# A change to a kernel

A Trainium2 kernel in Tile for eight cores. Each change is traced through the code before it is run; then its result is given, and at the end why.

## The inputs

From the reference program:

~~~python
kernel_name = 'mk_seq_postln_d1_jaxref_r4_0397bf'
~~~

The reference program's inputs, by name, type and shape, before any split over the cores:

~~~text
L0_attn_x: bfloat16 [4, 2048, 256]
L0_attn_Wq: bfloat16 [256, 256]
L0_attn_bq: bfloat16 [256]
L0_attn_Wk: bfloat16 [256, 256]
L0_attn_bk: bfloat16 [256]
L0_attn_Wv: bfloat16 [256, 256]
L0_attn_bv: bfloat16 [256]
L0_attn_Wo: bfloat16 [256, 256]
L0_attn_bo: bfloat16 [256]
L0_ffn_mosa_router_w: bfloat16 [256, 8]
L0_ffn_mosa_wqkv: bfloat16 [256, 8, 192]
L0_ffn_mosa_wo: bfloat16 [512, 256]
L0_ffn_dense_wqkv: bfloat16 [256, 8, 192]
L0_ffn_dense_wo: bfloat16 [512, 256]
~~~

## The kernel

This version passes the check below. Parts that the changes do not touch are left out, as marked.

~~~python
import numpy as np
import ml_dtypes
from concourse import bass, mybir
from concourse.libnrt import PhysicalAddress, get_dma_mask_from_physical, logical_to_physical_core_id
from concourse.kernels.custom_comms.operand import DstId, remote_transfer
F32 = mybir.dt.float32
F32R = mybir.dt.float32r
BF = mybir.dt.bfloat16
ACT = mybir.ActivationFunctionType
OP = mybir.AluOpType
# ... lines 11 to 16 stand in the diff
        "L0_attn_x": (("core_a", "core_b"), None, None),
        "L0_ffn_mosa_wqkv": (None, "hbm", None),
        "L0_ffn_mosa_wo": ("hbm", None),
        "L0_ffn_dense_wqkv": (None, "hbm", None),
        "L0_ffn_dense_wo": ("hbm", None),
    }
def _attn_tables():
    inv = (1.0 / np.power(np.float32(10000.0), np.arange(0, 16, 2, dtype=np.float32) / np.float32(16))).astype(np.float32)
    ang = np.arange(T, dtype=np.float32)[:, None] * inv[None, :]
    c, s = np.cos(ang).astype(np.float32), np.sin(ang).astype(np.float32)
    C = np.zeros((128, T), np.float32)
    S = np.zeros((128, T), np.float32)
# ... lines 29 to 34 left out
def _rot_tables():
    inv = np.power(np.float32(10000.0), -np.arange(16, dtype=np.float32) / np.float32(16)).astype(np.float32)
    ang = np.arange(T, dtype=np.float32)[:, None] * inv[None, :]
    c, s = np.cos(ang).astype(np.float32), np.sin(ang).astype(np.float32)
    return np.concatenate([c, c], 1), np.concatenate([-s, s], 1)
def _sel():
    m = np.zeros((128, 4, 128), np.float32)
    for gg in range(2):
# ... lines 43 to 47 left out
class Consts:
    def __init__(self, nc):
        t = lambda name, a: nc.inline_tensor(np.ascontiguousarray(a), name=name)
        C, S = _attn_tables()
        self.C, self.S = t("ropeC", C), t("ropeS", S)
        self.sel = t("sel", _sel().astype(BF16))
        self.ident = t("ident", np.eye(128).astype(BF16))
        self.ident32 = t("ident32", np.eye(128, dtype=np.float32))
        kone = np.zeros((128, 1), np.float32)
        kone[16::32] = 1
        self.kone = t("kone", kone)
        c, s = _rot_tables()
        dC, dS = np.ones((128, T), np.float32), np.zeros((128, T), np.float32)
        for h in range(2):
            dC[64 * h:64 * h + 32], dS[64 * h:64 * h + 32] = c.T, s.T
        self.dC, self.dS = t("dC", dC.astype(BF16)), t("dS", dS.astype(BF16))
        aux = np.zeros((T, 100), np.float32)
        aux[:, 0:32], aux[:, 64:96] = c, s
        self.aux = t("aux", aux.reshape(16, 128, 100).transpose(1, 0, 2).astype(BF16))
        k, q = np.arange(128)[:, None], np.arange(128)[None, :]
        self.tri = t("tri", (q >= k).astype(BF16))
        self.stri = t("stri", (k < q).astype(BF16))
        nm = np.zeros((128, 384), np.float32)
        nm[:, 0:128] = np.where(q <= k, 0, -1e30)
        nm[:, 256:384] = nm[:, 0:128]
        self.negm = t("negm", nm)
        self.iota = t("iota", np.tile(np.arange(256, dtype=np.float32), (128, 1)).astype(BF16))
        off = np.zeros((128, 9, 7), np.float32)
        for i in range(9):
            off[:, i, :] = (np.arange(7) + 1) * (2.0 / 8 ** (i + 1))
        self.off = t("off", off)
        ug = np.zeros((128, 4), np.float32)
        for h in range(4):
            ug[96 + h, h] = 1
        self.ug = t("ug", ug.astype(BF16))
def p2p(tc, dst, moves, expect, width):
    with tc.collective(replica_groups=ALL, shared_outs=[dst[:]], sems=2) as cc:
        passed = cc.remote_sem_update_broadcast(cc.sems[1]).ins
        for arm in tc.SwitchCoreId([mybir.EngineType.Pool], n=256):
# ... lines 87 to 89 left out
            for src, to, r in moves(rank):
# ... lines 91 to 97 left out
                tr.append(remote_transfer(dst_ids=[DstId(rid=pa.rid, pnc=pa.pnc)], dma_engine_mask=mask, remote_sem=cc.sems[0].sem, src=src, dst=to))
            cc.remote_dma_fused(tr)
            if expect(rank):
                cc.wait_inc(cc.sems[0], expect(rank), acquire=[dst[:]])
        cc.wait_inc(cc.sems[1], passed.remote_sem_inc(), acquire=[dst[:]])
# ... lines 103 to 114 left out
def mosa_topk(tc, K, P2, sp, pm, xg, ident, srt, half):
# ... lines 116 to 118 left out
    key = P2.tile([128, 4, 16], F32, name="mkey")
# ... lines 120 to 132 left out
    pw = pm.tile([128, 4], F32, name="pw", tag="m")
# ... lines 134 to 143 left out
    for i in range(9):
# ... lines 145 to 148 left out
        cs = sp.tile([128, 28], F32, name="cs")
# ... lines 150 to 174 left out
    pp = pm.tile([128, 8, 16], F32, name="ppre", tag="m")
# ... lines 176 to 179 left out
    need = sp.tile([128, 4, 1], F32, name="need")
# ... lines 181 to 187 left out
    pr = pm.tile([128, 4, 16], F32, name="prank", tag="m")
# ... lines 189 to 191 left out
    aux = P2.tile([128, 16, 100], BF, name="aux")
# ... lines 193 to 202 left out
def mosa_head(tc, K, P2, sp, pm, h, cn, Xn, key, aux, wm, wmA, ident, AVg, ST):
# ... lines 204 to 206 left out
        nc.vector.tensor_scalar(out=S[:, t, :], in0=cn["iota"][:], scalar1=key[:, h, t:t + 1], scalar2=None, op0=OP.is_equal)
# ... lines 208 to 230 left out
    qk = sp.tile([64, 2, 256], BF, name="mqk")
# ... lines 232 to 245 left out
        nc.tensor.matmul(pg[:, j:j + 1], ag[:, 128 * j:128 * j + 128], cn["ug"][0:100, h:h + 1], start=True, stop=True, skip_group_check=True)
# ... lines 247 to 253 left out
    nc.vector.tensor_tensor(out=sm[:], in0=ps[:], in1=cn["negm"][:], op=OP.add)
# ... lines 255 to 257 left out
    nc.vector.tensor_scalar(out=mx[:], in0=mx[:], scalar1=-0.125, scalar2=None, op0=OP.mult)
    yield
    Pm = sp.tile([128, 384], BF, name="mP", bufs=1)
    sums = sp.tile([128, 2], F32, name="msum")
    nc.scalar.activation(Pm[:, 0:128], sm[:, 0:128], ACT.Exp, scale=0.125, bias=mx[:, 0:1], accum_out=sums[:, 0:1])
    nc.scalar.activation(Pm[:, 128:384], sm[:, 128:384], ACT.Exp, scale=0.125, bias=mx[:, 1:2], accum_out=sums[:, 1:2])
    yield
    pt = pm.tile([128, 384], BF, name="ppt", tag="m")
    for i in range(3):
        nc.tensor.transpose(pt[:, 128 * i:128 * i + 128], Pm[:, 128 * i:128 * i + 128], ident[:])
    PT = sp.tile([128, 384], BF, name="mPT", bufs=1)
    nc.vector.tensor_copy(PT[:], pt[:])
    f = sp.tile([128, 2, 1], F32, name="mf")
    nc.vector.reciprocal(f[:, :, 0], sums[:])
    nc.vector.tensor_tensor(out=f[:, :, 0], in0=f[:, :, 0], in1=gt[:], op=OP.mult)
    yield
    pav = pm.tile([128, 2, 64], F32, name="pav", tag="m")
    nc.tensor.matmul(pav[:, 0, :], PT[:, 0:128], V[:, 0, :], start=True, stop=True, skip_group_check=True)
    nc.tensor.matmul(pav[:, 1, :], PT[:, 128:256], V[:, 0, :], start=True, stop=False, skip_group_check=True)
    nc.tensor.matmul(pav[:, 1, :], PT[:, 256:384], V[:, 1, :], start=False, stop=True, skip_group_check=True)
    nc.vector.tensor_tensor(out=AVg[h][:], in0=pav[:], in1=f[:].broadcast_to([128, 2, 64]), op=OP.mult)
    yield
    for j in range(2):
        for t4 in range(4):
# ... lines 282 to 289 stand in the diff
        nc = tc.nc
        self.ident = G.tile([128, 128], BF, name="ident")
        self.ident32 = G.tile([128, 128], F32, name="ident32")
        self.woP = po.tile([128, 4, 256], F32R, name="woP", bufs=1)
        self.bcb = po.tile([128, 256], F32, name="bcb", bufs=1)
        self.wr32 = po.tile([128, 2, 8], F32, name="wr32", bufs=1)
        self.xo = po.tile([128, 8, 256], BF, name="xo", bufs=1)
        self.xr = pe.tile([128, 8, 256], BF, name="xr")
        self.sel = pe.tile([128, 512], BF, name="sel")
        self.Ct = pe.tile([128, T], F32, name="Ct")
        self.St = pe.tile([128, T], F32, name="St")
        self.wn = {k: pe.tile([128, 2, 256], BF, name="wn" + k) for k in "qkvo"}
        self.bn = {k: pe.tile([128, 2], BF, name="bn" + k) for k in "qkv"}
        self.bo = pe.tile([1, 256], BF, name="bo")
        self.kon = pe.tile([128, 1], F32, name="kon")
# ... lines 305 to 311 stand in the diff
        self.Ka = [pl.tile([128, T], F32R, name=f"Ka{g}") for g in range(4)]
        self.Qa = [pl.tile([128, 1024], F32R, name=f"Qa{g}") for g in range(4)]
        self.Vc = pl.tile([128, 16, 256], F32R, name="Vc")
        self.NZ = 4
        self.Vz = [pl.tile([128, 4, 4, 128], F32R, name=f"Vz{i}") for i in range(self.NZ)]
        self.On, self.accs, self.built = {}, {}, 0
        self.load(half)
    def load(self, half):
        nc, I, K = self.nc, self.I, self.K
        gblk = [half, half + 2, 1 - half, 3 - half]
        xsrc = I["L0_attn_x"].rearrange("a (n p) c -> (a p) n c", p=128)
        def load_x(lb):
            d = self.xo if lb < 2 else self.xr
            nc.sync.dma_start(out=d[:, 4 * (lb % 2):4 * (lb % 2) + 4, :], in_=xsrc[:, bass.ds(gblk[lb] * 4, 4), :])
        def load_tab(lb):
            nc.sync.dma_start(out=self.Ct[:, 512 * lb:512 * lb + 512], in_=K.C[:, bass.ds(gblk[lb] * 512, 512)])
            nc.sync.dma_start(out=self.St[:, 512 * lb:512 * lb + 512], in_=K.S[:, bass.ds(gblk[lb] * 512, 512)])
        def load_w(e, k):
            e.dma_start(out=self.wn[k][:], in_=I["L0_attn_W" + k].rearrange("(a p) c -> p a c", p=128))
        def load_b(e, k):
            e.dma_start(out=self.bn[k][:], in_=I["L0_attn_b" + k].rearrange("(a p) -> p a", p=128))
        nc.scalar.dma_start(out=self.sel[:], in_=K.sel[:])
        load_w(nc.scalar, "k")
        nc.sync.dma_start(out=self.ident[:], in_=K.ident[:])
# ... lines 336 to 338 left out
        nc.scalar.dma_start(out=self.kon[:], in_=K.kone[:])
        load_tab(0)
        load_b(nc.scalar, "q")
        load_w(nc.scalar, "v")
        for lb in range(1, 4):
            load_x(lb)
        for lb in range(1, 4):
            load_tab(lb)
        load_w(nc.sync, "o")
        load_b(nc.sync, "v")
# ... lines 349 to 358 stand in the diff
            nc.vector.tensor_copy(self.xT[c][:, 512 * lb:512 * lb + 512], pt[:])
# ... lines 360 to 369 stand in the diff
                nc.tensor.matmul(pb[:, oh, s:s + 1], self.sel[:, 128 * s:128 * s + 128], self.bn[k][:, oh:oh + 1], start=True, stop=True, skip_group_check=True)
        nc.vector.tensor_copy(self.bias[k][:], pb[:])
# ... lines 372 to 464 stand in the diff
        nc, po = self.nc, self.po
        a = self.accs.pop((qb, g))
        aT = po.tile([128, 16, 32], F32, name="aT", bufs=1)
        nc.vector.transpose(aT[:].rearrange("p b d -> p (b d)"), a[:])
        rc = po.tile([128, 16, 1], F32, name="rc", bufs=1)
        nc.vector.reciprocal(rc[:], aT[:, :, 16:17])
        nT = po.tile([128, 16, 32], F32R, name="nT", bufs=1)
        nc.vector.tensor_tensor(out=nT[:], in0=aT[:], in1=rc[:].broadcast_to([128, 16, 32]), op=OP.mult)
# ... lines 473 to 481 stand in the diff
        for c, us in enumerate(ch):
            s = sc.pop(c)
            n = len(us)
            P = self.pP.tile([128, 3, 512], F32R, name="P")
            nc.scalar.activation(P[:, 0:n, :], s[:, 0:n, :], ACT.Exp, scale=0.25)
            if c + 2 < len(ch):
                sc[c + 2] = self.qk(ch[c + 2])
            for i, (qb, g, kt, j) in enumerate(us):
# ... lines 490 to 503 stand in the diff
            yield
        r = po.tile([128, 4, 256], F32, name="r", bufs=1)
        for q2 in range(2):
            y = pm.tile([128, 2, 256], F32, name="py", tag=tag)
            for i in range(2):
                for g in range(4):
                    nc.tensor.matmul(y[:, i, :], self.On[(qb, g)][:, 128 * (2 * q2 + i):128 * (2 * q2 + i) + 128], self.woP[:, g, :], start=(g == 0), stop=(g == 3), skip_group_check=True)
# ... lines 511 to 513 left out
            nc.vector.tensor_tensor(out=h, in0=y[:], in1=self.xo[:, 4 * qb + 2 * q2:4 * qb + 2 * q2 + 2, :], op=OP.add)
            nc.gpsimd.tensor_tensor(out=h, in0=h, in1=self.bcb[:].rearrange("p (o c) -> p o c", o=1).broadcast_to([128, 2, 256]), op=OP.add)
            yield
        for g in range(4):
            self.On.pop((qb, g))
        xf = r
        norm4(nc, po, self.K.mh, [xf[:, t, :] for t in range(4)], [r[:, t, :] for t in range(4)])
# ... lines 521 to 524 left out
        for q2 in range(2):
            pt = pm.tile([128, 512], F32, name="pxt", tag=tag)
            for i in range(2):
                for c in range(2):
                    nc.tensor.transpose(pt[:, 256 * i + 128 * c:256 * i + 128 * c + 128], xf[:, 2 * q2 + i, 128 * c:128 * c + 128], self.ident32[:])
            xt = po.tile([128, 512], F32, name="xt", bufs=1)
            nc.vector.tensor_copy(xt[:], pt[:])
            yield
            ps = pm.tile([128, 2, 8], F32, name="prs", tag=tag)
            for i in range(2):
                for c in range(2):
                    nc.tensor.matmul(ps[:, i, :], xt[:, 256 * i + 128 * c:256 * i + 128 * c + 128], self.wr32[:, c, :], start=(c == 0), stop=(c == 1), skip_group_check=True)
            nc.vector.tensor_copy(mine[:, 2 * q2:2 * q2 + 2, 128:136], ps[:])
            yield
        def moves(rank):
            s = rank % 2
            d = XN[qb][:, 4 * s:4 * s + 4, :]
            return [(mine[:], d, rank), (mine[:], d, rank ^ 1)]
        p2p(self.tc, XN[qb], moves, lambda rank: 16, 8)
        yield
class Phase2:
    def __init__(self, tc, I, K, half, G, pA, XN):
        self.tc, self.nc, self.I, self.K, self.half, self.XN = tc, tc.nc, I, K, half, XN
        nc = tc.nc
# ... lines 549 to 555 stand in the diff
        self.Va = [pA.tile([128, 8, 4, 4, 32], BF, name="Va0")]
# ... lines 557 to 569 stand in the diff
        self.nc.gpsimd.memset(va[:].bitcast(F32), 0.0)
        self.nc.gpsimd.memset(va[:, :, :, :, 16:17], 1.0)
    def xn(self, t):
        b = t // 4
        return self.XN[b // 2][:].bitcast(BF)[:, 4 * (b % 2) + t % 4, 0:256]
    def proj_steps(self, b, pm, tag, tp):
        nc = self.nc
        for c in range(2):
            p = pm.tile([128, 512], BF, name="pxt2", tag=tag)
            for i in range(4):
                nc.tensor.transpose(p[:, 128 * i:128 * i + 128], self.xn(4 * b + i)[:, 128 * c:128 * c + 128], self.ident[:])
            nc.vector.tensor_copy(self.XT[c][:, 512 * b:512 * b + 512], p[:])
            yield
# ... lines 583 to 599 stand in the diff
            for c in range(2):
# ... lines 601 to 612 stand in the diff
        nc.sync.dma_start(out=self.wm[:], in_=I["L0_ffn_mosa_wqkv"].rearrange("(a p) n d -> p a n d", p=128))
# ... lines 614 to 620 stand in the diff
        for c in range(2):
            for x in range(2):
                srm = self.wm[:, c, :, 64 * x:64 * x + 64]
                nc.gpsimd.tensor_copy(self.wmA[:, c, x, :, 0:64], srm)
# ... lines 625 to 634 stand in the diff
        for h in range(2):
            self.nc.tensor.matmul(s[:, h, 128 * d:512], self.KT[pr][64 * h:64 * h + 64, 128 * kt:128 * kt + 128], self.QT[pr][64 * h:64 * h + 64, 512 * qb + 128 * d:512 * qb + 512], start=True, stop=True)
        return s
    def fin(self, sp, qb, pr):
        nc = self.nc
        for h in range(2):
            a = self.accs.pop((qb, pr, h))
            aT = sp.tile([128, 16, 32], F32, name="aT2", bufs=1)
            nc.vector.transpose(aT[:].rearrange("p b d -> p (b d)"), a[:])
            rc = sp.tile([128, 16, 1], F32, name="rc2")
            nc.vector.reciprocal(rc[:], aT[:, :, 16:17])
# ... lines 646 to 652 stand in the diff
        sc = {0: self.qk(*ch[0]), 1: self.qk(*ch[1])}
# ... lines 654 to 660 stand in the diff
            for h in range(2):
                if kt >= 4 * qb:
                    nc.gpsimd.tensor_tensor(out=P[:, h, 128 * d:128 * d + 128], in0=P[:, h, 128 * d:128 * d + 128], in1=self.cn["tri"][:], op=OP.mult)
                if kt == 0:
                    self.accs[(qb, pr, h)] = pacc.tile([128, 512], F32, name=f"acc{h}")
                nc.tensor.matmul(self.accs[(qb, pr, h)][:, 128 * d:512], self.Va[kt // 8][:, kt % 8, 2 * pr + h].rearrange("p j d -> p (j d)"), P[:, h, 128 * d:512], start=(kt == 0), stop=(kt == 4 * qb + 3), skip_group_check=True)
            if kt == 4 * qb + 3:
# ... lines 668 to 688 stand in the diff
        part = pF.tile([128, 2, nq, 2, 256], BF, name=f"part{qbs[0]}", tag="part")
        for n, qb in enumerate(qbs):
            for q2 in range(2):
                p = pm.tile([128, 2, 256], F32, name="po", tag="m")
                for i in range(2):
                    t = 4 * qb + 2 * q2 + i
                    sl = slice(128 * t, 128 * t + 128)
                    for h in range(4):
                        nc.tensor.matmul(p[:, i, :], self.On[:, h, sl], self.wod[:, h, :], start=(h == 0), stop=False, skip_group_check=True)
                    for pr in range(2):
                        nc.tensor.matmul(p[:, i, :], self.Z[:, pr, sl], self.wom[:, pr, :], start=False, stop=(pr == 1), skip_group_check=True)
                    nc.vector.scalar_tensor_tensor(out=part[:, q2, n, i, :], in0=self.xn(t), scalar=0.5, in1=p[:, i, :], op0=OP.mult, op1=OP.add)
                yield
        rx = pF.tile([128, 2, nq, 2, 256], BF, name=f"rx{qbs[0]}", tag="rx")
        flat = lambda a: a.rearrange("p n i c -> p (n i c)")
        def moves(rank):
            s = rank % 2
            return [(flat(part[:, s]), flat(rx[:, s]), rank), (flat(part[:, 1 - s]), flat(rx[:, s]), rank ^ 1)]
        p2p(tc, rx, moves, lambda rank: 16, 8)
        yield
        r = pF.tile([128, nq * 2, 256], F32, name=f"fr{qbs[0]}", tag="fr")
        nc.vector.tensor_tensor(out=r[:], in0=rx[:, 0].rearrange("p n i c -> p (n i) c"), in1=rx[:, 1].rearrange("p n i c -> p (n i) c"), op=OP.add)
        o = pF.tile([128, nq * 2, 256], BF, name=f"fo{qbs[0]}", tag="fo")
        for k in range(0, nq * 2, 2):
            norm4(nc, sp, self.K.mh, [o[:, k + i, :] for i in range(2)], [r[:, k + i, :] for i in range(2)])
            yield
        ro = RO[qbs[0]]
        p2p(tc, ro, lambda rank: [(o[:].rearrange("p k c -> p (k c)"), ro[rank], 0)], lambda rank: 64 if rank == 0 else 0, 8)
        for n, qb in enumerate(qbs):
            for s in range(2):
                for i in range(2):
                    dst = out.rearrange("b (q s i p) c -> q s i b p c", q=4, s=2, i=2)[qb, s, i]
                    src = ro[:].rearrange("(b s) p (k c) -> s k b p c", s=2, c=256)[s, 2 * n + i]
                    nc.sync.dma_start(out=dst, in_=src)
        yield
def kernel(tc, ins, outs):
    nc = tc.nc
    K = Consts(nc)
    half = nc.sync.snap(nc.sync.partition_id() % 2)
    RO = {0: nc.dram_tensor("ro0", [8, 128, 1024], BF), 2: nc.dram_tensor("ro2", [8, 128, 512], BF), 3: nc.dram_tensor("ro3", [8, 128, 512], BF)}
    def chain(*gs):
        for g in gs:
            yield from g
    with tc.sbuf_pool(name="glob", bufs=1) as G:
        K.mh = G.tile([128, 4], F32, name="mhalf")
        nc.vector.memset(K.mh[:], -0.5)
        XN = [G.tile([128, 8, 136], F32, name=f"XN{i}") for i in range(2)]
        post = tc.sbuf_pool(name="post", bufs=2)
        po = post.__enter__()
        long = tc.sbuf_pool(name="long", bufs=1)
        pl = long.__enter__()
        pPc = tc.sbuf_pool(name="pP", bufs=3)
        pP = pPc.__enter__()
        early = tc.sbuf_pool(name="early", bufs=1, side="right")
        pe = early.__enter__()
        tmp = tc.sbuf_pool(name="tmp", bufs=2, side="right")
        tp = tmp.__enter__()
        A = Attn1(tc, ins, K, half, G, po, pl, pe, tp, pP)
        with tc.psum_pool(name="setup", bufs=8) as pp:
            A.setup(pp)
        ctx = {}
        def swap():
            tmp.__exit__(None, None, None)
# ... lines 752 to 787 stand in the diff
~~~

## The check

Each version is built for the chip and then run in the instruction-level simulator with its race detector on. The run must end, and the outputs must be finite and agree with the reference within bounds. A version can fail by a data race, a semaphore race, a deadlock, NaN or inf, wrong values, a read of memory that it has not written, or a refusal by the build. The simulator fills memory that was never written with NaN and refuses most reads of bytes that still belong to an earlier tile. Tile gives a tile its slot at its first write; tiles of one tag take their slots in the order in which the code first writes them, while other ready work may be reordered; a deadlock over slots is found when the kernel is built. The race detector takes semaphore waits and drains, with what follows from them, as order. Queue order serves between TensorE's matmuls and transposes, except in the row-tile case below; on another engine it does not order a compute instruction's write after an earlier compute instruction's read, whatever the distance. It also counts as data races, when nothing orders them, two engines on one PSUM bank and 32-partition quadrant, reads included; two matmuls from different row tiles of one tiling mode into one bank and quadrant; and two Pool instructions in which different Q7 cores both read or both write the same 16 partitions, the cores being counted from each operand's start partition. A wait on an engine's compute instruction covers its earlier compute instructions. Most reads of SBUF or PSUM bytes last written under another tensor's name are refused, padding included.

## Change 1, to the kernel above

~~~diff
--- before.py
+++ after.py
@@ -11,6 +11,8 @@
 AX = mybir.AxisListType
 T = 2048
 ALL = [list(range(8))]
+SWAP8 = [(i + 8) % 16 if i < 16 else i for i in range(32)]
+SWAP16 = [(i + 16) % 32 for i in range(32)]
 BF16 = ml_dtypes.bfloat16
 def input_shard_spec():
     return {
@@ -282,8 +284,32 @@
             p = pm.tile([128, 512], BF, name="pst", tag="m")
             for i in range(4):
                 nc.tensor.transpose(p[:, 128 * i:128 * i + 128], S[:, 4 * t4 + i, 128 * j:128 * j + 128], ident[:])
-            nc.vector.tensor_copy(ST[0][:, j, 512 * t4:512 * t4 + 512], p[:])
-            yield
+            nc.scalar.copy(ST[h % 2][:, j, 512 * t4:512 * t4 + 512], p[:])
+            yield
+def par(*gs):
+    gs = list(gs)
+    while gs:
+        for g in list(gs):
+            try:
+                next(g)
+                yield
+            except StopIteration:
+                gs.remove(g)
+class Fill:
+    def __init__(self, items):
+        self.items, self.done = list(items), set()
+    def step(self):
+        while self.items:
+            try:
+                next(self.items[0][1])
+                return
+            except StopIteration:
+                self.done.add(self.items.pop(0)[0])
+    def need(self, key):
+        while self.items and key not in self.done:
+            for _ in self.items[0][1]:
+                pass
+            self.done.add(self.items.pop(0)[0])
 class Attn1:
     def __init__(self, tc, I, K, half, G, po, pl, pe, tp, pP):
         self.tc, self.nc, self.I, self.K, self.po, self.tp, self.pP = tc, tc.nc, I, K, po, tp, pP
@@ -305,7 +331,7 @@
         self.wrt = pe.tile([128, 2, 8], BF, name="wrt")
         self.ones1 = pe.tile([1, 128], BF, name="ones1")
         self.xT = [pe.tile([128, T], BF, name=f"xT{c}") for c in range(2)]
-        self.wT = {k: pe.tile([128, 2, 2, 512], BF, name="wT" + k) for k in "qk"}
+        self.wT = {k: pe.tile([128, 2, 2, 256], BF, name="wT" + k) for k in "qk"}
         self.wvT = pe.tile([128, 2, 256], BF, name="wvT")
         self.woT = pe.tile([128, 2, 256], BF, name="woT")
         self.bias = {k: pe.tile([128, 2, 4], F32, name="bias" + k) for k in "qk"}
@@ -349,10 +375,10 @@
         nc.sync.dma_start(out=self.bo[:], in_=I["L0_attn_bo"].rearrange("(a c) -> a c", a=1))
         nc.sync.dma_start(out=self.ident32[:], in_=K.ident32[:])
         nc.sync.dma_start(out=self.wrt[:], in_=I["L0_ffn_mosa_router_w"].rearrange("(a p) n -> p a n", p=128))
-    def transposes_x(self, pp, lb):
+    def transposes_x(self, pp, lb, cs=(0, 1)):
         nc = self.nc
         x = self.xo if lb < 2 else self.xr
-        for c in range(2):
+        for c in cs:
             pt = pp.tile([128, 512], BF, name="ptr", tag="a")
             for i in range(4):
                 nc.tensor.transpose(pt[:, 128 * i:128 * i + 128], x[:, 4 * (lb % 2) + i, 128 * c:128 * c + 128], self.ident[:])
@@ -360,10 +386,10 @@
     def arr_w(self, pp, k):
         nc = self.nc
         for oh in range(2):
+            pt = pp.tile([128, 2, 256], F32, name="pw", tag="a")
             for c in range(2):
-                pt = pp.tile([128, 512], F32, name="pw", tag="a")
-                nc.tensor.matmul(pt[:], self.wn[k][:, oh, 128 * c:128 * c + 128], self.sel[:], start=True, stop=True)
-                nc.scalar.copy(self.wT[k][:, c, oh, :], pt[:])
+                nc.tensor.matmul(pt[:, c, :], self.wn[k][:, oh, 128 * c:128 * c + 128], self.sel[:, 0:256], start=True, stop=True, skip_group_check=True)
+            nc.scalar.copy(self.wT[k][:, oh], pt[:])
         pb = pp.tile([128, 2, 4], F32, name="pb", tag="a")
         for oh in range(2):
             for s in range(4):
@@ -372,93 +398,103 @@
         if k == "k":
             for oh in range(2):
                 nc.vector.tensor_tensor(out=self.bias[k][:, oh, 0:2], in0=self.bias[k][:, oh, 0:2], in1=self.kon[:, 0:1].broadcast_to([128, 2]), op=OP.add)
-    def tr_w(self, pp, k, dst):
+    def tr_w(self, pp, k, dst, eng=None):
         nc = self.nc
         pt = pp.tile([128, 2, 256], BF, name="pwt", tag="a")
         for oh in range(2):
             for c in range(2):
                 nc.tensor.transpose(pt[:, c, 128 * oh:128 * oh + 128], self.wn[k][:, oh, 128 * c:128 * c + 128], self.ident[:])
-        nc.scalar.copy(dst[:], pt[:])
+        (eng or nc.scalar.copy)(dst[:], pt[:])
     def rope_steps(self, pp, k, g, lb):
         nc = self.nc
         oh, gg = g // 2, g % 2
         sl = slice(512 * lb, 512 * lb + 512)
-        ts = []
-        for s in range(2):
-            p = pp.tile([128, 512], F32, name=f"prope{s}", tag="a")
-            o = (2 * s + gg) * 128
-            nc.tensor.matmul(p[:], self.wT[k][:, 0, oh, o:o + 128], self.xT[0][:, sl], start=True, stop=False)
-            yield
-            nc.tensor.matmul(p[:], self.wT[k][:, 1, oh, o:o + 128], self.xT[1][:, sl], start=False, stop=True)
-            t = self.tp.tile([128, 512], F32, name=f"t{s}")
-            nc.vector.scalar_tensor_tensor(out=t[:], in0=p[:], scalar=self.bias[k][:, oh, 2 * s + gg:2 * s + gg + 1], in1=(self.St if s else self.Ct)[:, sl], op0=OP.add, op1=OP.mult)
-            ts.append(t)
-            if s == 0:
+        p = pp.tile([128, 512], F32, name="prope", tag="a")
+        for c in range(2):
+            nc.tensor.matmul(p[:], self.wT[k][:, oh, c, 128 * gg:128 * gg + 128], self.xT[c][:, sl], start=(c == 0), stop=(c == 1))
+            if c == 0:
                 yield
+        ts = [self.tp.tile([128, 512], F32, name=f"t{s}") for s in range(2)]
+        nc.vector.scalar_tensor_tensor(out=ts[0][:], in0=p[:], scalar=self.bias[k][:, oh, gg:gg + 1], in1=self.Ct[:, sl], op0=OP.add, op1=OP.mult)
+        nc.vector.stream_shuffle(ts[1][:], p[:], SWAP8)
+        nc.vector.scalar_tensor_tensor(out=ts[1][:], in0=ts[1][:], scalar=self.bias[k][:, oh, 2 + gg:3 + gg], in1=self.St[:, sl], op0=OP.add, op1=OP.mult)
         dst = self.Ka if k == "k" else self.Qa
         nc.gpsimd.tensor_tensor(out=dst[g][:, sl], in0=ts[0][:], in1=ts[1][:], op=OP.add)
         yield
     def rope(self, *a):
         for _ in self.rope_steps(*a):
             pass
-    def vproj(self, pp, lp):
+    def vproj(self, pp, lp, eng):
         nc = self.nc
         p = pp.tile([128, 2, 256], F32, name="pv", tag="a")
         for i in range(2):
             lt = 2 * lp + i
             for c in range(2):
                 nc.tensor.matmul(p[:, i, :], self.xT[c][:, 128 * lt:128 * lt + 128], self.wvT[:, c, :], start=(c == 0), stop=(c == 1), skip_group_check=True)
-        nc.scalar.copy(self.Vc[:, 2 * lp:2 * lp + 2, :], p[:])
+        eng(self.Vc[:, 2 * lp:2 * lp + 2, :], p[:])
     def build_vz(self, n):
         g, k4 = (n // 4) % 4, n % 4
         for j in range(4):
             self.nc.gpsimd.tensor_copy(self.Vz[n % self.NZ][:, :, j, 32 * j:32 * j + 16], self.Vc[:, 4 * k4:4 * k4 + 4, 64 * g + 16 * j:64 * g + 16 * j + 16])
+    def init_vz(self, i, e):
+        v = self.Vz[i][:].bitcast(F32)
+        e.memset(v, 0.0)
+        e.memset(v.rearrange("p k j m -> p k (j m)")[:, :, 16:16 + 480 + 1:160], 1.0)
     def setup(self, pp):
         nc = self.nc
         nc.vector.memset(self.ones1[:], 1.0)
-        for i in range(self.NZ):
-            v = self.Vz[i][:].bitcast(F32)
-            (nc.gpsimd if i < 2 else nc.vector).memset(v, 0.0)
-            (nc.gpsimd if i < 2 else nc.vector).memset(v.rearrange("p k j m -> p k (j m)")[:, :, 16:16 + 480 + 1:160], 1.0)
+        self.init_vz(0, nc.gpsimd)
         self.arr_w(pp, "k")
         self.transposes_x(pp, 0)
         self.rope(pp, "k", 0, 0)
         self.arr_w(pp, "q")
         self.rope(pp, "q", 0, 0)
         self.tr_w(pp, "v", self.wvT)
-        for lb in range(1, 4):
-            self.transposes_x(pp, lb)
-            self.rope(pp, "k", 0, lb)
-            if lb == 1:
-                for lp in range(4):
-                    self.vproj(pp, lp)
-                for n in range(2):
-                    self.build_vz(n)
-        for lp in range(4, 8):
-            self.vproj(pp, lp)
-        for n in range(2, self.NZ):
-            self.build_vz(n)
-        self.tr_w(pp, "o", self.woT)
+        for lp in range(2):
+            self.vproj(pp, lp, nc.scalar.copy)
+        self.build_vz(0)
+        for i in range(1, self.NZ):
+            self.init_vz(i, nc.gpsimd)
+    def out_consts(self, pp):
+        nc = self.nc
+        self.tr_w(pp, "o", self.woT, nc.vector.tensor_copy)
+        yield
         for g in range(4):
             p = pp.tile([128, 256], F32, name="pwo", tag="a")
             nc.tensor.matmul(p[:], self.sel[:, 128 * (g % 2):128 * (g % 2) + 128], self.woT[:, g // 2, :], start=True, stop=True)
             nc.vector.tensor_copy(self.woP[:, g, :], p[:])
+            yield
         p = pp.tile([128, 256], F32, name="pbc", tag="a")
         for c in range(2):
             nc.tensor.matmul(p[:], self.bn["v"][:, c:c + 1].broadcast_to([128, 128]), self.woT[:, c, :], start=(c == 0), stop=False)
         nc.tensor.matmul(p[:], self.ones1[:], self.bo[:], start=False, stop=True)
         nc.vector.tensor_copy(self.bcb[:], p[:])
         nc.vector.tensor_copy(self.wr32[:], self.wrt[:])
-    def proj_fills(self, pm):
+        yield
+    def steps_x(self, pm, lb):
+        for _ in range(2):
+            self.transposes_x(pm, lb, (_,))
+            yield
+    def steps_v(self, pm, lb):
+        for lp in (2 * lb, 2 * lb + 1):
+            self.vproj(pm, lp, self.nc.vector.tensor_copy)
+            yield
+        self.build_vz(lb)
+    def fills(self, pm):
+        q = [(("k", 0, 0), iter(())), (("q", 0, 0), iter(())), (("v", 0), iter(()))]
+        for lb in range(1, 4):
+            q += [(("x", lb), self.steps_x(pm, lb)), (("k", 0, lb), self.rope_steps(pm, "k", 0, lb)), (("v", lb), self.steps_v(pm, lb))]
         for g in range(1, 4):
-            yield from self.rope_steps(pm, "q", g, 0)
-            for lb in range(4):
-                yield from self.rope_steps(pm, "k", g, lb)
-        for g in range(4):
-            yield from self.rope_steps(pm, "q", g, 1)
+            q.append((("q", g, 0), self.rope_steps(pm, "q", g, 0)))
+            q += [(("k", g, lb), self.rope_steps(pm, "k", g, lb)) for lb in range(4)]
+        q.append((("o",), self.out_consts(pm)))
+        q += [(("q", g, 1), self.rope_steps(pm, "q", g, 1)) for g in range(4)]
+        return q
     def qk(self, us):
         s = self.psc.tile([128, 3, 512], F32, name="s")
         for i, (qb, g, kt, j) in enumerate(us):
+            self.F.need(("k", g, kt // 4))
+            self.F.need(("q", g, qb))
             self.nc.tensor.matmul(s[:, i, :], self.Ka[g][32 * j:32 * j + 17, 128 * kt:128 * kt + 128], self.Qa[g][32 * j:32 * j + 17, 512 * qb:512 * qb + 512], start=True, stop=True)
         return s
     def fin(self, qb, g):
@@ -473,9 +509,9 @@
         o = po.tile([128, 512], F32R, name="on", bufs=4)
         nc.vector.transpose(o[:], nT[:].rearrange("p b d -> p (b d)"))
         self.On[(qb, g)] = o
-    def loop(self, psc, pacc, fill):
-        nc = self.nc
-        self.psc = psc
+    def loop(self, psc, pacc, F):
+        nc = self.nc
+        self.psc, self.F = psc, F
         units = [(qb, g, kt, j) for qb in range(2) for g in range(4) for kt in range(16) for j in range(4)]
         ch = [units[i:i + 3] for i in range(0, len(units), 3)]
         sc = {0: self.qk(ch[0]), 1: self.qk(ch[1])}
@@ -490,14 +526,17 @@
                 if (kt, j) == (0, 0):
                     self.accs[(qb, g)] = pacc.tile([128, 512], F32, name="acc")
                 nv = 4 * (4 * qb + g) + kt // 4
+                if nv < 4:
+                    F.need(("v", nv))
                 nc.tensor.matmul(self.accs[(qb, g)][:], self.Vz[nv % self.NZ][:, kt % 4, j, :], P[:, i, :], start=(kt, j) == (0, 0), stop=(kt, j) == (15, 3))
                 if (kt % 4, j) == (3, 3) and nv + self.NZ < 32:
                     self.build_vz(nv + self.NZ)
                 if (kt, j) == (15, 3):
                     self.fin(qb, g)
-            next(fill, None)
-        for _ in fill:
-            pass
+            F.step()
+            if c < 14:
+                F.step()
+        F.need(None)
     def finish_steps(self, pm, qb, tag, XN):
         nc, po = self.nc, self.po
         while (qb, 3) not in self.On:
@@ -549,7 +588,6 @@
         self.wd = pA.tile([128, 2, 4, 192], BF, name="wd")
         self.dC = pA.tile([128, T], BF, name="dC")
         self.dS = pA.tile([128, T], BF, name="dS")
-        self.WA = pA.tile([128, 2, 2, 2, 4, 64], BF, name="WA")
         self.XT = [pA.tile([128, T], BF, name=f"XT{c}") for c in range(2)]
         self.QT = [pA.tile([128, T], BF, name=f"QT{p}") for p in range(2)]
         self.KT = [pA.tile([128, T], BF, name=f"KT{p}") for p in range(2)]
@@ -557,13 +595,6 @@
         nc.sync.dma_start(out=self.wd[:], in_=I["L0_ffn_dense_wqkv"].rearrange("(a p) n d -> p a n d", p=128))
         nc.sync.dma_start(out=self.dC[:], in_=K.dC[:])
         nc.sync.dma_start(out=self.dS[:], in_=K.dS[:])
-        nc.gpsimd.memset(self.WA[:].bitcast(F32), 0.0)
-        for c in range(2):
-            for x in range(2):
-                src = self.wd[:, c, :, 64 * x:64 * x + 64]
-                nc.gpsimd.tensor_copy(self.WA[:, c, x, 0], src)
-                nc.gpsimd.tensor_copy(self.WA[:, c, x, 1, :, 0:16], src[:, :, 16:32])
-                nc.gpsimd.tensor_copy(self.WA[:, c, x, 1, :, 16:32], src[:, :, 0:16])
         self.init_va(self.Va[0])
         self.accs = {}
     def init_va(self, va):
@@ -583,17 +614,16 @@
         sl = slice(512 * b, 512 * b + 512)
         for x in (1, 0):
             for pr in range(2):
-                ts = []
-                for s in range(2):
-                    p = pm.tile([128, 512], F32, name="pdp", tag=tag)
-                    for c in range(2):
-                        nc.tensor.matmul(p[:], self.WA[:, c, x, s, 2 * pr:2 * pr + 2, :], self.XT[c][:, sl], start=(c == 0), stop=(c == 1))
-                        if c == 0:
-                            yield
-                    t = tp.tile([128, 512], F32, name=f"t{s}")
-                    nc.vector.tensor_tensor(out=t[:], in0=p[:], in1=(self.dS if s else self.dC)[:, sl], op=OP.mult)
-                    ts.append(t)
-                    yield
+                p = pm.tile([128, 512], F32, name="pdp", tag=tag)
+                for c in range(2):
+                    nc.tensor.matmul(p[:], self.wd[:, c, 2 * pr:2 * pr + 2, 64 * x:64 * x + 64], self.XT[c][:, sl], start=(c == 0), stop=(c == 1))
+                    if c == 0:
+                        yield
+                ts = [tp.tile([128, 512], F32, name=f"t{s}") for s in range(2)]
+                nc.vector.tensor_tensor(out=ts[0][:], in0=p[:], in1=self.dC[:, sl], op=OP.mult)
+                nc.vector.stream_shuffle(ts[1][:], p[:], SWAP16)
+                nc.vector.tensor_tensor(out=ts[1][:], in0=ts[1][:], in1=self.dS[:, sl], op=OP.mult)
+                yield
                 nc.gpsimd.tensor_tensor(out=(self.KT if x else self.QT)[pr][:, sl], in0=ts[0][:], in1=ts[1][:], op=OP.add)
         for t in range(4 * b, 4 * b + 4):
             p = pm.tile([128, 4, 64], F32, name="pdv", tag=tag)
@@ -601,12 +631,17 @@
                 nc.tensor.matmul(p[:], self.XT[c][:, 128 * t:128 * t + 128], self.wd[:, c, :, 128:192], start=(c == 0), stop=(c == 1))
             nc.vector.tensor_copy(self.Va[t // 8][:, t % 8, :, :, 0:16], p[:].rearrange("p h (j d) -> p h j d", j=4))
             yield
-    def init_b(self, pB):
-        nc, I, K = self.nc, self.I, self.K
+    def init_b1(self, pB):
+        nc = self.nc
         self.Va.append(pB.tile([128, 8, 4, 4, 32], BF, name="Va1"))
         self.init_va(self.Va[1])
-        self.cn = {}
-        for k, (s, d) in {"tri": ([128, 128], BF), "iota": ([128, 256], BF), "negm": ([128, 384], F32), "ug": ([128, 4], BF)}.items():
+        self.On = pB.tile([128, 4, T], BF, name="dOn")
+        self.cn = {"tri": pB.tile([128, 128], BF, name="c_tri")}
+        nc.sync.dma_start(out=self.cn["tri"][:], in_=self.K.tri[:])
+    def init_b2(self, pB):
+        nc, I, K = self.nc, self.I, self.K
+        self.scr = pB.tile([128, 16, 4], F32, name="scr")
+        for k, (s, d) in {"iota": ([128, 256], BF), "negm": ([128, 384], F32), "ug": ([128, 4], BF)}.items():
             self.cn[k] = pB.tile(s, d, name="c_" + k)
             nc.sync.dma_start(out=self.cn[k][:], in_=getattr(K, k)[:])
         self.wm = pB.tile([128, 2, 4, 192], BF, name="wm")
@@ -614,7 +649,7 @@
         self.wom = pB.tile([128, 2, 256], BF, name="wom")
         nc.sync.dma_start(out=self.wom[:], in_=I["L0_ffn_mosa_wo"].rearrange("(a p) c -> p a c", p=128))
         self.wod = pB.tile([128, 4, 256], BF, name="wod")
-        nc.vector.memset(self.wod[:], 0.0)
+        nc.vector.memset(self.wod[:].bitcast(F32), 0.0)
         for j in range(4):
             nc.sync.dma_start(out=self.wod[32 * j:32 * j + 16, :, :], in_=I["L0_ffn_dense_wo"].rearrange("(h j d) c -> j d h c", h=4, j=4)[j])
         self.wmA = pB.tile([128, 2, 2, 4, 96], BF, name="wmA")
@@ -625,10 +660,8 @@
                 nc.gpsimd.tensor_copy(self.wmA[:, c, x, :, 64:80], srm[:, :, 16:32])
                 nc.gpsimd.tensor_copy(self.wmA[:, c, x, :, 80:96], srm[:, :, 0:16])
         self.AVg = [pB.tile([128, 2, 64], BF, name=f"AVg{h}") for h in range(4)]
-        self.ST = [pB.tile([128, 2, T], BF, name="ST")]
+        self.ST = [pB.tile([128, 2, T], BF, name=f"ST{h}") for h in range(2)]
         self.Z = pB.tile([128, 2, T], BF, name="Z")
-        self.On = pB.tile([128, 4, T], BF, name="dOn")
-        self.scr = pB.tile([128, 16, 4], F32, name="scr")
     def qk(self, qb, pr, kt):
         d = max(0, kt - 4 * qb)
         s = self.psc.tile([128, 2, 512], F32, name="s2")
@@ -646,7 +679,7 @@
             nT = sp.tile([128, 16, 32], BF, name="nT2", bufs=1)
             nc.vector.tensor_tensor(out=nT[:], in0=aT[:], in1=rc[:].broadcast_to([128, 16, 32]), op=OP.mult)
             nc.vector.transpose(self.On[:, 2 * pr + h, 512 * qb:512 * qb + 512], nT[:].rearrange("p b d -> p (b d)"))
-    def dense(self, qbs, sp, pP, psc, pacc, fill, per):
+    def dense(self, qbs, sp, psc, pacc, fill, per):
         nc = self.nc
         self.psc = psc
         ch = [(qb, pr, kt) for qb in qbs for pr in range(2) for kt in range(4 * qb + 4)]
@@ -654,7 +687,7 @@
         for c, (qb, pr, kt) in enumerate(ch):
             s = sc.pop(c)
             d = max(0, kt - 4 * qb)
-            P = pP.tile([128, 2, 512], BF, name="P2t")
+            P = sp.tile([128, 2, 512], BF, name="P2t", bufs=3)
             nc.scalar.activation(P[:, :, 128 * d:512], s[:, :, 128 * d:512], ACT.Exp, scale=0.125)
             if c + 2 < len(ch):
                 sc[c + 2] = self.qk(*ch[c + 2])
@@ -668,21 +701,26 @@
                 self.fin(sp, qb, pr)
             for _ in range(per):
                 next(fill, None)
-    def mosa(self, pB, sp, pm):
+    def topk(self, pB, sp, pm):
         nc, half = self.nc, self.half
         for i in range(2):
             nc.sync.dma_start(out=self.scr[:, 8 * i:8 * i + 8, :], in_=self.XN[i][:, :, bass.ds(128 + 4 * half, 4)])
         srt = self.I["L0_ffn_mosa_router_w"].rearrange("(a p) n -> p a n", p=128)[:, :, bass.ds(4 * half, 4)]
-        key, aux = yield from mosa_topk(self.tc, self.K, pB, sp, pm, self.scr, self.ident, srt, half)
-        for h in range(4):
-            yield from mosa_head(self.tc, self.K, pB, sp, pm, h, self.cn, self.xn, key, aux, self.wm, self.wmA, self.ident, self.AVg, self.ST)
-            o = 64 * (h % 2)
-            for tb in range(4):
-                p = pm.tile([128, 512], F32, name="pz", tag="m")
-                for j in range(2):
-                    nc.tensor.matmul(p[o:o + 64, :], self.AVg[h][:, j, :], self.ST[0][:, j, 512 * tb:512 * tb + 512], start=(j == 0), stop=(j == 1))
-                nc.vector.tensor_copy(self.Z[o:o + 64, h // 2, 512 * tb:512 * tb + 512], p[o:o + 64, :])
-                yield
+        self.key, self.aux = yield from mosa_topk(self.tc, self.K, pB, sp, pm, self.scr, self.ident, srt, half)
+    def heads(self, pB, sp, pm):
+        key, aux = self.key, self.aux
+        yield from par(self.head(pB, sp, pm, 0, key, aux), self.head(pB, sp, pm, 1, key, aux))
+        yield from par(self.head(pB, sp, pm, 2, key, aux), self.head(pB, sp, pm, 3, key, aux))
+    def head(self, pB, sp, pm, h, key, aux):
+        nc = self.nc
+        yield from mosa_head(self.tc, self.K, pB, sp, pm, h, self.cn, self.xn, key, aux, self.wm, self.wmA, self.ident, self.AVg, self.ST)
+        o = 64 * (h % 2)
+        for tb in range(4):
+            p = pm.tile([128, 512], F32, name="pz", tag="m")
+            for j in range(2):
+                nc.tensor.matmul(p[o:o + 64, :], self.AVg[h][:, j, :], self.ST[h % 2][:, j, 512 * tb:512 * tb + 512], start=(j == 0), stop=(j == 1))
+            nc.vector.tensor_copy(self.Z[o:o + 64, h // 2, 512 * tb:512 * tb + 512], p[o:o + 64, :])
+            yield
     def out_steps(self, qbs, pm, sp, pF, RO, out):
         nc, tc = self.nc, self.tc
         nq = len(qbs)
@@ -752,36 +790,55 @@
             early.__exit__(None, None, None)
             ctx["pAc"] = tc.sbuf_pool(name="pA", bufs=1, side="right")
             pA = ctx["pAc"].__enter__()
-            z = pA.tile([128, 1024], BF, name="zero")
-            nc.vector.memset(z[:], 0.0)
-            for ro in RO.values():
-                n = ro.shape[2]
-                for r in range(8):
-                    nc.sync.dma_start(out=ro[r], in_=z[:, 0:n])
             ctx["D"] = Phase2(tc, ins, K, half, G, pA, XN)
             ctx["D"].ident = A.ident
             ctx["tp2c"] = tc.sbuf_pool(name="tp2", bufs=1, side="right")
             ctx["tp2"] = ctx["tp2c"].__enter__()
             yield
+            z = pA.tile([128, 1, 1024], BF, name="zero")
+            nc.vector.memset(z[:].bitcast(F32), 0.0)
+            for ro in RO.values():
+                n = ro.shape[2]
+                nc.sync.dma_start(out=ro[:].rearrange("r p x -> p r x"), in_=z[:, :, 0:n].broadcast_to([128, 8, n]))
+            yield
         def dproj(bs, pm, tag):
             for b in bs:
                 yield from ctx["D"].proj_steps(b, pm, tag, ctx["tp2"])
         with tc.psum_pool(name="sc", bufs=2) as psc, tc.psum_pool(name="acc", bufs=1) as pacc, tc.psum_pool(name="misc", bufs=1) as pm:
-            A.loop(psc, pacc, chain(A.proj_fills(pm), swap(), A.finish_steps(pm, 0, "a", XN), dproj((0, 1), pm, "a")))
+            A.loop(psc, pacc, Fill(A.fills(pm) + [("swap", swap()), ("f0", A.finish_steps(pm, 0, "a", XN)), ("d01", dproj((0, 1), pm, "a"))]))
         D = ctx["D"]
         pPc.__exit__(None, None, None)
         long.__exit__(None, None, None)
-        with tc.sbuf_pool(name="pB", bufs=1) as pB, tc.sbuf_pool(name="sp", bufs=2) as sp, tc.sbuf_pool(name="pF", bufs=1) as pF, tc.sbuf_pool(name="pP2", bufs=2) as pP2, \
-                tc.psum_pool(name="sc2", bufs=2) as psc, tc.psum_pool(name="acc2", bufs=1) as pacc, tc.psum_pool(name="m2", bufs=2) as pm:
-            D.init_b(pB)
-            f = A.finish_steps(pm, 1, "m", XN)
-            D.dense((0, 1), sp, pP2, psc, pacc, f, 1)
-            for _ in chain(f, dproj((2, 3), pm, "m")):
+        pB1c = tc.sbuf_pool(name="pB1", bufs=1, side="right")
+        pB1 = pB1c.__enter__()
+        sp1c = tc.sbuf_pool(name="sp1", bufs=2, side="right")
+        sp1 = sp1c.__enter__()
+        D.init_b1(pB1)
+        with tc.psum_pool(name="sc2", bufs=2) as psc, tc.psum_pool(name="acc2", bufs=1) as pacc, tc.psum_pool(name="m2", bufs=2) as pm:
+            def late():
+                post.__exit__(None, None, None)
+                ctx["c2"] = tc.sbuf_pool(name="pB2", bufs=1)
+                ctx["pB2"] = ctx["c2"].__enter__()
+                ctx["c3"] = tc.sbuf_pool(name="sp", bufs=2)
+                ctx["sp"] = ctx["c3"].__enter__()
+                D.init_b2(ctx["pB2"])
+                yield
+                yield from par(dproj((2, 3), pm, "m"), D.topk(ctx["pB2"], ctx["sp"], pm))
+            def rest():
+                yield from D.heads(ctx["pB2"], ctx["sp"], pm)
+                ctx["c4"] = tc.sbuf_pool(name="pF", bufs=1)
+                ctx["pF"] = ctx["c4"].__enter__()
+                for qbs in ((0, 1), (2,)):
+                    yield from D.out_steps(qbs, pm, ctx["sp"], ctx["pF"], RO, outs[0])
+            f = chain(A.finish_steps(pm, 1, "m", XN), late())
+            D.dense((0, 1), sp1, psc, pacc, f, 1)
+            for _ in f:
                 pass
-            f = chain(D.mosa(pB, sp, pm), D.out_steps((0, 1), pm, sp, pF, RO, outs[0]), D.out_steps((2,), pm, sp, pF, RO, outs[0]))
-            D.dense((2, 3), sp, pP2, psc, pacc, f, 3)
-            for _ in chain(f, D.out_steps((3,), pm, sp, pF, RO, outs[0])):
+            f = rest()
+            D.dense((2, 3), sp1, psc, pacc, f, 4)
+            for _ in chain(f, D.out_steps((3,), pm, ctx["sp"], ctx["pF"], RO, outs[0])):
                 pass
-        ctx["tp2c"].__exit__(None, None, None)
-        ctx["pAc"].__exit__(None, None, None)
-        post.__exit__(None, None, None)
+        for k in ("c4", "c3", "c2"):
+            ctx[k].__exit__(None, None, None)
+        for c in (sp1c, pB1c, ctx["tp2c"], ctx["pAc"]):
+            c.__exit__(None, None, None)
~~~

### Trace

1. Hunks in order:
- Shuffle masks `SWAP8`, `SWAP16`.
- `mosa_head` ends with ScalarE copies into `ST[h % 2]`.
- New `par` and `Fill`.
- `wT` becomes [128, oh, c, 256]; `arr_w` packs both c into one bank.
- `rope_steps`: one PSUM tile plus `stream_shuffle`.
- `vproj` and `tr_w` take an engine; Vz init and builds move; `out_consts`, `steps_x`, `steps_v`, `fills`.
- `qk` and `loop` call `F.need`.
- `WA` is removed; the dense projection reads `wd` and shuffles.
- `init_b` splits in two; `ST` is doubled; P2t moves to `sp1`, bufs=3.
- `mosa` splits into `topk`, `heads`, `head`.
- `RO` is zeroed by one broadcast DMA per tensor; `post` closes early; pools open inside generators.

2. `arr_w`: [128, 2, 256] F32 is 2048 bytes, one bank. Both matmuls use start=True. The second clears the bank's bits, but c=0 is already final and nothing accumulates on it, so its data stay. `wT[k][:, oh]` is [128, 2, 256], and the reader takes `[:, oh, c, 128*gg...]`. Write and read layouts agree.

3. Does the shuffle reproduce the old s=1 product? The old columns were `(2*s+gg)*128`, so s=0 covers columns 0..255, exactly `sel[:, 0:256]`. `SWAP8` exchanges rows 0..7 with 8..15 in each group of 32 and fixes 16..31. The s=1 bias still comes from `sel` over four blocks and is added after the shuffle. Row 16 carries the bias one through s=0. How `_sel` and the sign table are filled is left out, but a half-swap of 16 rotary rows matches them. The shuffle reads PSUM and writes SBUF on VectorE; the Trainium skill's VectorE page lists STREAM_SHUFFLE as a 32-way permute at 1×, with a PSUM column.

4. Dense projection: the old WA s=1 swapped columns 0:16 and 16:32 and zeroed the rest. `SWAP16` swaps 16-row halves in every 32-row group; rows 32..63 of each head meet `dS` = 0. Those PSUM values are finite, so the product is 0. The stationary slice `wd[:, c, 2*pr:2*pr+2, 64*x:64*x+64]` is 2 runs of 64 at step 192, partitions still in dim 0. `p` is fully written, 128 rows by 512. Values agree.

5. `Fill` by hand. The list starts with three empty keys, then x1, k(0,1), v1, x2 and so on. Unit 0 needs k(0,0) and q(0,0), which `setup` emitted. kt=4 needs k(0,1), so x1 is drained first. A key is marked done only at StopIteration, so `("v", 1)` implies that `build_vz(1)` after the last yield was emitted. nv=0 uses build 0 from setup. At nv=0's end `build_vz(4)` takes Vc block 0; at nv=3's end build 7 takes block 3, emitted by v3. `init_vz(1..3)` precedes the builds on the same engine and partitions. No Vz or Vc read is early.

6. Could `need` run past `swap`? Every requested key lies before it. `early` closes only after `out_consts` and all q(g,1), so sel, wT, xT, woT and wrt have had their last readers emitted. `need(None)` comes after the last `fin`, so `finish_steps(0)` does not spin.

7. Zeroing: `z` [128, 1, 1024] is filled through F32, 512 words, then read as `[128, 8, n]` with step 0 in the source. The skill's DMA page permits a repeating source; each destination element is named once. `z` is first written after a yield, but the DMAs follow the memset in Tile's dependencies, and `ro` goes out through `shared_outs` as before.

8. Pools. Right stack: pA, tp2, pB1, sp1, closed in reverse. Left: glob, post; `late` runs after `finish_steps(1)`, closes post, then opens pB2, sp, later pF; closed c4, c3, c2. Space: WA frees 4 KiB, wT 4 KiB and post its tiles, against 8 KiB more ST; growth is covered. PSUM: 2×2+2+2 = 8 banks.

9. `ctx["pF"]` is read eagerly in the last `chain` call. `rest` sets it at next number 4h+1, where h is the yields of one head. Dense (2,3) has 24+32 = 56 chunks, 224 steps, so h up to 55 is enough. The visible yields are 4+8+4 = 16; more are left out.

10. Is On of qb=2 read before it is emitted? `fin` for qb=2 comes at c=23, after 92 steps. `out_steps((0, 1))` yields 4+1+2+1 = 8, so qb=2's first matmul is at step 4h+9. It is early if h ≤ 20. Sixteen yields are printed; five more must sit in the roughly 47 omitted lines of S build, gather, projection, gates and scores. That is plausible but not shown.

11. Interleaved heads and one-slot tags. `mP` has bufs=1: head 1's Pm waits for head 0's transposes into pt0. The m order is pt0, pt1, pav0, pav1, with two slots. pt0 does not depend on Pm1. PT1 waits for PT0's readers, pav0; pt1 holds one m slot, and pt0's slot is free after PT0's copy, so pav0 takes it. Then PT1, then pav1. No cycle.

12. S lives until the last transposes of its head. With one slot, head 1's first S write would wait for head 0's end, while head 1's m tiles precede head 0's later ones in tag order: a cycle. Its allocation is left out; `sp` defaults to 2 slots, which would suffice. This stays the main open risk.

13. ST: heads 0 and 1 use ST0 and ST1, heads 2 and 3 come after both, so overwrites are ordered by tracked readers. In `par(dproj, topk)`, dproj holds one m slot across a yield, and the work left on that tile waits on nothing of topk.

14. Weighing: no printed line gives a fault. Riskiest are the interleaved heads; the printed one-slot tags mP and mPT close by step 11, while S and the yield count rest on unseen lines. A pass is expected, with a slot deadlock the next likeliest, then an early read of On.

Verdict before the run: it passes the check (chance of passing: 60 in 100).

### Result

The version was refused by the build.

~~~text
AssertionError: matmul: the stationary operand (lhsT) lowers to [[1536, 128], [192, 2], [1, 64]], which must be a [K, M] pattern with exactly one free dimension (got 3 dims including the partition dim); slice or rearrange lhsT so its free dims merge (the compiler back end: "RHS AP can only have one free dimension")
~~~

## Trying a fix

The build refuses a stationary operand with two free dims. All numbers in [[1536, 128], [192, 2], [1, 64]] belong to lhsT. A row of wd holds 2*4*192 = 1536 elements, so [1536, 128] is the partition dim; [192, 2] steps between two heads and [1, 64] runs inside one. Change 1 set this off in proj_steps by passing wd[:, c, 2 * pr:2 * pr + 2, 64 * x:64 * x + 64] straight to the matmul. Heads lie 192 apart and the slice is 64 wide, so the dims cannot merge. Step 4 saw these two runs and let them through. A repair can put the two heads next to each other. A packed copy without the swapped half keeps one 128-column matmul per c and the shuffle; two 64-column matmuls per c would also serve, at twice the count. The V slice of wd is a moving operand, and the other printed new stationary slices have one free dim.

~~~diff
--- before.py
+++ after.py
@@ -589,4 +589,5 @@
         self.dC = pA.tile([128, T], BF, name="dC")
         self.dS = pA.tile([128, T], BF, name="dS")
+        self.WA = pA.tile([128, 2, 2, 4, 64], BF, name="WA")
         self.XT = [pA.tile([128, T], BF, name=f"XT{c}") for c in range(2)]
         self.QT = [pA.tile([128, T], BF, name=f"QT{p}") for p in range(2)]
@@ -596,4 +597,7 @@
         nc.sync.dma_start(out=self.dC[:], in_=K.dC[:])
         nc.sync.dma_start(out=self.dS[:], in_=K.dS[:])
+        for c in range(2):
+            for x in range(2):
+                nc.gpsimd.tensor_copy(self.WA[:, c, x], self.wd[:, c, :, 64 * x:64 * x + 64])
         self.init_va(self.Va[0])
         self.accs = {}
@@ -617,5 +621,5 @@
                 p = pm.tile([128, 512], F32, name="pdp", tag=tag)
                 for c in range(2):
-                    nc.tensor.matmul(p[:], self.wd[:, c, 2 * pr:2 * pr + 2, 64 * x:64 * x + 64], self.XT[c][:, sl], start=(c == 0), stop=(c == 1))
+                    nc.tensor.matmul(p[:], self.WA[:, c, x, 2 * pr:2 * pr + 2, :], self.XT[c][:, sl], start=(c == 0), stop=(c == 1))
                     if c == 0:
                         yield
~~~

Heads in WA lie 64 apart and are 64 wide, so the lhsT dims merge to [1, 128]. The four copies fill every byte of WA, and their readers wait for them. WA takes 2 KiB per partition where the passing kernel held 4 KiB beside the long pools, so that phase still fits. What the refusal may have hidden remains: slots of the interleaved heads, the number of yields before On is read, and the later pool total, all partly on left-out lines. A pass is somewhat likelier than not. Chance of passing: 62 in 100.

The patched version was refused by the build.

~~~text
(StreamTranspose: I-710)Source Kernel "test_kernel:timed_kernel"File "kernel.py",line 510 [INTERNAL_ERROR] [NCC_IXCG864] ISA check failed - Please open a support ticket at https:/issues/new. You may also be able to obtain more information using the 'XLA_IR_DEBUG' and 'XLA_HLO_DEBUG' environment variables.
~~~

### A second try, on top of the first

The lhsT refusal is gone; another fault that it hid now shows. The message names a StreamTranspose at line 510 of kernel.py and fails its ISA check; it prints no operand or clause. By the hunk headers, line 509 is `o = po.tile([128, 512], F32R, name="on", bufs=4)` and line 510 is `nc.vector.transpose(o[:], nT[:]...)` in Attn1.fin. Both operands are F32R. The F32 transpose at line 504 is not the one named. The change leaves line 510 as it stood in the passing kernel, so no printed line of it explains the refusal; that the F32R element type is refused is only likely. A repair can give the transpose plain F32 on both sides and still round into F32R for the woP matmuls. The dead tile aT can take the transposed data, and a tensor_copy then rounds it into o.

~~~diff
--- before.py
+++ after.py
@@ -505,8 +505,9 @@
         rc = po.tile([128, 16, 1], F32, name="rc", bufs=1)
         nc.vector.reciprocal(rc[:], aT[:, :, 16:17])
-        nT = po.tile([128, 16, 32], F32R, name="nT", bufs=1)
+        nT = po.tile([128, 16, 32], F32, name="nT", bufs=1)
         nc.vector.tensor_tensor(out=nT[:], in0=aT[:], in1=rc[:].broadcast_to([128, 16, 32]), op=OP.mult)
         o = po.tile([128, 512], F32R, name="on", bufs=4)
-        nc.vector.transpose(o[:], nT[:].rearrange("p b d -> p (b d)"))
+        nc.vector.transpose(aT[:].rearrange("p b d -> p (b d)"), nT[:].rearrange("p b d -> p (b d)"))
+        nc.vector.tensor_copy(o[:], aT[:].rearrange("p b d -> p (b d)"))
         self.On[(qb, g)] = o
     def loop(self, psc, pacc, F):
~~~

Both transposes of Attn1.fin are now F32 to F32, so no F32R operand reaches that instruction, and o still receives rounded values. aT is last read by the multiply into nT, which the second transpose follows by dependency; no tile is added. The weak point is the cause itself: the same F32R line passed before the change, so the message may rest on something else. Behind it the number of yields before On is read is still untested. Failure is more likely. Chance of passing: 42 in 100.

The patched version passed the check.

The patched version passed the check but was not run on a chip. The packed `WA` cures the stationary operand and keeps the shuffle, at the cost of four Pool copies. The run does not prove the F32R reading of the second try. "another fault that it hid" is not shown either: the passing kernel already held that F32R transpose. The F32 hunk adds a `tensor_copy` per `fin`; no run tested it alone.

## Why change 1 failed

The deciding rule is given by the first message: a stationary operand is a [K, M] pattern with exactly one free dimension. Before the change `WA` held the heads 64 wide and adjacent, so its slice of two heads merged into one run of 128; that packing protected the dense projection.

The second refusal has no cause that the runs bear out. The line it names is the same in the kernel that passed before the change, with the same F32R tiles, so the element type alone does not explain it. The build accepted the version in which that transpose is F32 to F32 and a copy rounds into `o`. That shows the form to be accepted, and no rule against F32R follows from it.

On a chip. The build refuses this version, so no program exists and nothing reaches a chip.

The trace in hindsight. Step 4 went wrong. It wrote out the deciding shape, "2 runs of 64 at step 192, partitions still in dim 0", and closed on values and on the partition rule, as if a stationary operand might have two free dimensions. The hunk that deletes the `WA` copies should have raised the question why that packing existed. `wT`, `sel` and `XT` are read as single contiguous runs when stationary, and `Va` is read through `.rearrange("p j d -> p (j d)")`. The other read of `wd` by a matmul, `self.wd[:, c, :, 128:192]`, takes it as the moving operand, so it gave no licence. Step 14 then says that no printed line gives a fault, which is false: the printed matmul line in `proj_steps` gives it.

Step 8 calls the growth covered without a sum. Its 4 KiB for `WA` is right for the change alone; the patched version takes 2 KiB of it back. The 4 KiB of `wT` lies in the pool `early`, which `swap` closes before `ST` is allocated in either version, so it does not offset the second `ST`.

Steps 9, 10 and 12 left open the `ctx["pF"]` read, the order of `On`, and S under two heads. The patched version keeps those lines and passes the check, so none of them fails it.

No step of the trace looks at the transpose in `Attn1.fin`, and the diff gave no reason to, since the change leaves it alone.

To carry over. When a change drops a packing copy and feeds a matmul's stationary operand straight from a wider tile, write its step and count pairs and check that the free dimensions merge into one.
